# A change to a kernel

A Trainium2 kernel in Tile for eight cores. Each change is traced through the code before it is run; then its result is given, and at the end why.

## The inputs

From the reference program:

~~~python
kernel_name = 'mk_recurrent_d1_jaxref_r8_5aaa19'
_drawn_inputs = setup_float32
def setup_float32(seed: int=0):
    np.random.seed(seed)
    _w = jnp.asarray
    def _L0_attn_setup():
        import jax, jax.numpy as jnp
        import numpy as np
        KEY_DIM = 128
        SCALE = KEY_DIM ** (-0.5)
        key = jax.random.key(0)
        k1, k2, k3, k4 = jax.random.split(key, 4)
        B, S, E = (4, 256, 128)
        x = jax.random.normal(k1, (B, S, E), dtype=jnp.float32)
        WQ = jax.random.normal(k2, (KEY_DIM, E), dtype=jnp.float32) * E ** (-0.5)
        WK = jax.random.normal(k3, (KEY_DIM, E), dtype=jnp.float32) * E ** (-0.5)
        WV = jax.random.normal(k4, (KEY_DIM, E), dtype=jnp.float32) * E ** (-0.5)
        return {'x': x, 'WQ': WQ, 'WK': WK, 'WV': WV}
    _L0_attn_in = _L0_attn_setup()
    def _L0_ffn_setup():
        import jax, jax.numpy as jnp
        import numpy as np
        EPS = 1e-06
        N_EXPERTS = 8
        def _rms_norm(x, scale, eps=EPS):
            mean_sq = jnp.mean(x.astype(jnp.float32) ** 2, axis=-1, keepdims=True)
            s = scale.astype(jnp.float32) * jax.lax.rsqrt(mean_sq + eps)
            return x * s.astype(x.dtype)
        def _dist2(x, y):
            nx = jnp.sum(x ** 2, axis=-1)[..., :, None]
            ny = jnp.sum(y ** 2, axis=-1)[..., None, :]
            return nx + ny - 2.0 * (x @ y.T)
        key = jax.random.key(0)
        ks = jax.random.split(key, 5)
        dim, hidden, E = (128, 256, N_EXPERTS)
        x = jax.random.normal(ks[0], (4, 256, dim), dtype=jnp.float32)
        scale = jnp.ones((dim,), dtype=jnp.float32)
        centroids = jax.random.normal(ks[1], (E, dim), dtype=jnp.float32)
        up_w = jax.random.normal(ks[2], (E, dim, hidden * 2), dtype=jnp.float32) * dim ** (-0.5)
        down_w = jax.random.normal(ks[3], (E, hidden, dim), dtype=jnp.float32) * hidden ** (-0.5)
        return {'x': x, 'scale': scale, 'centroids': centroids, 'up_w': up_w, 'down_w': down_w}
    _L0_ffn_in = _L0_ffn_setup()
    _d = {'L0_attn_x': _L0_attn_in['x'], 'L0_attn_WQ': _L0_attn_in['WQ'], 'L0_attn_WK': _L0_attn_in['WK'], 'L0_attn_WV': _L0_attn_in['WV'], 'L0_ffn_scale': _L0_ffn_in['scale'], 'L0_ffn_centroids': _L0_ffn_in['centroids'], 'L0_ffn_up_w': _L0_ffn_in['up_w'], 'L0_ffn_down_w': _L0_ffn_in['down_w']}
    _x0 = _d['L0_attn_x']
    _d['L0_attn_x'] = jax.random.normal(jax.random.fold_in(jax.random.key(0), 1), (4, 512, 128), dtype=_x0.dtype)
    del _x0
    return _d
def setup_float32(seed=0):
    import zlib
    import numpy as np
    out = dict(_drawn_inputs(seed))
    spreads = {'L0_ffn_scale': (1.0, 0.2)}
    factors = {}
    for name, (base, spread) in spreads.items():
        noise = np.random.default_rng([zlib.crc32(name.encode()), seed]).standard_normal(out[name].shape)
        drawn = base * np.exp(spread * noise) if base else spread * noise
        out[name] = jnp.asarray(drawn.astype(out[name].dtype))
    for name, factor in factors.items():
        out[name] = (out[name] * factor).astype(out[name].dtype)
    return out
def setup_inputs():
    return {k: jnp.asarray(v).astype(jnp.bfloat16) for k, v in setup_float32(0).items()}
~~~

## The kernel

This version passes the check below.

~~~python
from contextlib import ExitStack
import concourse.bass as bass
import concourse.tile as tile
from concourse import mybir
from concourse.libnrt import PhysicalAddress
from concourse.replica_groups import get_dma_mask_from_physical
BF = mybir.dt.bfloat16
F32 = mybir.dt.float32
ALU = mybir.AluOpType
ACT = mybir.ActivationFunctionType
AX = mybir.AxisListType
NEG = -1.0e30
SCALE = 128.0 ** -0.5
def input_shard_spec():
    return {"L0_attn_x": (("core_a", "core_b"), None, None)}
def kernel(tc, ins, outs):
    nc = tc.nc
    x, out = ins["L0_attn_x"], outs[0]
    wq, wk, wv = ins["L0_attn_WQ"], ins["L0_attn_WK"], ins["L0_attn_WV"]
    scale, cent = ins["L0_ffn_scale"], ins["L0_ffn_centroids"]
    up, down = ins["L0_ffn_up_w"], ins["L0_ffn_down_w"]
    mm = nc.tensor.matmul
    dve, act, gp, pe = nc.vector, nc.scalar, nc.gpsimd, nc.tensor
    with ExitStack() as es:
        pool = es.enter_context(tc.sbuf_pool(name="sb", bufs=1))
        ps = es.enter_context(tc.psum_pool(name="ps", bufs=1))
        def sb(shape, dt, name):
            return pool.tile(shape, dt, name=name)
        def bank(tag, name, dt=F32):
            return ps.tile([128, 512 if dt == F32 else 1024], dt, name=name, tag=tag)
        def fl(ap):
            return ap.rearrange("p a b -> p (a b)")
        every = [sb([128, 8, 128], BF, f"every{i}") for i in range(2)]
        res = [sb([128, 128], BF, f"res{i}") for i in range(2)]
        with tc.manual_schedule():
            x_sb = sb([128, 4, 128], BF, "x_sb")
            cent_sb = sb([8, 128], BF, "cent_sb")
            sc_d = sb([128, 1], BF, "sc_d")
            wqk = sb([128, 2, 128], BF, "wqk")
            wv_sb = sb([128, 128], BF, "wv_sb")
            up_sb = sb([128, 8, 512], BF, "up_sb")
            dn_sb = sb([128, 8, 2, 128], BF, "dn_sb")
            nc.sync.dma_start(out=x_sb[:], in_=x.rearrange("b (p j) e -> p (b j) e", p=128))
            act.preload_act_table_set("natural_log_exp_and_others")
            act.dma_start(out=sc_d[:], in_=scale.rearrange("(d o) -> d o", o=1))
            nc.sync.dma_start(out=cent_sb[:], in_=cent[:, :])
            act.dma_start(out=wqk[:, 0, :], in_=wq[:, :])
            nc.sync.dma_start(out=wqk[:, 1, :], in_=wk[:, :])
            nc.sync.dma_start(out=up_sb[:, 0:4], in_=up[0:4].rearrange("e d h -> d e h"))
            nc.sync.dma_start(out=wv_sb[:], in_=wv[:, :])
            nc.sync.dma_start(out=up_sb[:, 4:8], in_=up[4:8].rearrange("e d h -> d e h"))
            nc.sync.dma_start(out=dn_sb[:], in_=down.rearrange("e (p k) d -> p e k d", k=2))
            one = sb([128, 128], BF, "one")
            dve.memset(one[:], 1.0)
            zero = sb([128, 128], BF, "zero")
            dve.memset(zero[:], 0.0)
            cneg = sb([128, 128], F32, "cneg")
            dve.memset(cneg[:], -1.0 / 128)
            hneg = sb([128, 128], F32, "hneg")
            dve.memset(hneg[:], -0.5)
            eps = sb([128, 2], F32, "eps")
            dve.memset(eps[:, 0:1], 1e-5)
            dve.memset(eps[:, 1:2], 1e-11)
            V = sb([128, 4, 129], BF, "V")
            dve.memset(V[:, :, 128:129], 1.0)
            vpar = dve.partition_id() % 2
            ident = sb([128, 128], BF, "ident")
            gp.affine_select(out=ident[:], in_=one[:], pattern=[[1, 128]], compare_op=ALU.is_equal, fill=0.0, base=0, channel_multiplier=-1)
            mS = sb([128, 3, 128], BF, "mS")
            mT = sb([128, 3, 128], BF, "mT")
            for k, op in ((0, ALU.is_gt), (1, ALU.is_ge)):
                gp.affine_select(out=mS[:, k], in_=zero[:], pattern=[[-1, 128]], compare_op=op, fill=NEG, base=0, channel_multiplier=1)
            cmat = sb([128, 128], F32, "cmat")
            gp.affine_select(out=cmat[:], in_=cneg[:], pattern=[[1, 128]], compare_op=ALU.not_equal, fill=1.0 - 1.0 / 128, base=0, channel_multiplier=-1)
            for k, op in ((0, ALU.is_gt), (1, ALU.is_ge)):
                gp.affine_select(out=mT[:, k], in_=zero[:], pattern=[[1, 128]], compare_op=op, fill=NEG, base=0, channel_multiplier=-1)
            scf = sb([128, 1], F32, "scf")
            gp.tensor_copy(scf[:], sc_d[:])
            own = lambda i: bass.ds(vpar + 2 * i, 1)
            xv = x_sb[:].rearrange("p (i q) d -> p i q d", q=2)
            warm_t = bank("P2", "warm")
            def warm(n, w=512, wt=None):
                for _ in range(n):
                    mm((wt or warm_t)[:, 0:w].rearrange("p (a b) -> p a b", b=128), lhsT=one[:], rhs=one[:].rearrange("p (a b) -> p a b", a=1).broadcast_to([128, w // 128, 128]), start=True, stop=True)
            warm(4)
            S = [bank(f"S{i}", f"S{i}") for i in range(2)]
            def prefill(dst, pair, kinds, n0=0):
                for n, kd in enumerate(kinds):
                    c = 128 * (n0 + n)
                    mm(dst[:, c:c + 128], lhsT=ident[:], rhs=pair[:, kd, :], start=(c == 0), stop=False, skip_group_check=True)
            xl = sb([128, 4, 128], BF, "xl")
            st = sb([128, 4, 6], F32, "st")
            mv = sb([128, 4, 2], F32, "mv")
            dve.tensor_copy(mS[:, 2], mS[:, bass.ds(vpar, 1), :])
            dve.bn_stats(out=st[:, 0], in_=x_sb[:, own(0), :])
            dve.bn_stats(out=st[:, 1], in_=x_sb[:, own(1), :])
            dve.bn_aggr(out=mv[:, 0], in_=st[:, 0])
            dve.tensor_copy(xl[:, 0:2].rearrange("p i (q d) -> p i q d", q=1), xv[:, :, bass.ds(vpar, 1), :])
            dve.bn_aggr(out=mv[:, 1], in_=st[:, 1])
            prefill(S[0], mS, (1, 0, 2, 0))
            warm(1, 256)
            p_c = bank("P0", "p_c", BF)
            pe.transpose(p_c[:, 0:8], cent_sb[:], ident[0:8, 0:8])
            warm(1, 256)
            p_x = bank("P1", "p_x", BF)
            for i in range(2):
                pe.transpose(p_x[:, 128 * i:128 * i + 128], xl[:, i], ident[:])
            c2 = sb([128, 8], F32, "c2")
            dve.tensor_tensor(c2[:], p_c[:, 0:8], sc_d[:].broadcast_to([128, 8]), ALU.mult)
            sq = sb([128, 8], F32, "sq")
            act.activation(sq[:], p_c[:, 0:8], ACT.Square)
            dve.tensor_copy(xl[:, 2:4].rearrange("p i (q d) -> p i q d", q=1), xv[:, :, bass.ds(vpar * -1 + 1, 1), :])
            lnv = sb([128, 2, 4], F32, "lnv")
            rs = sb([128, 2, 4], F32, "rs")
            act.activation(lnv[:, 1, 0:2], mv[:, 0:2, 1], ACT.Ln, bias=eps[:, 1:2], scale=1.0 + 1e-6)
            act.activation(lnv[:, 0, 0:2], mv[:, 0:2, 1], ACT.Ln, bias=eps[:, 0:1])
            act.activation(rs[:, :, 0:2], lnv[:, :, 0:2], ACT.Exp, scale=-0.5)
            xoT = sb([128, 256], BF, "xoT")
            act.copy(xoT[:], p_x[:, 0:256])
            dve.bn_stats(out=st[:, 2], in_=xl[:, 2])
            p_m = bank("P5", "p_m")
            mm(p_m[:, 0:8], lhsT=cmat[:], rhs=c2[:], start=True, stop=True)
            p_n = bank("P3", "p_n")
            mm(p_n[:, 0:8], lhsT=hneg[:], rhs=sq[:], start=True, stop=True)
            p_a = bank("P4", "p_a")
            mm(p_a[:, 0:128], lhsT=wqk[:, 0], rhs=wqk[:, 1], start=True, stop=True)
            cT = sb([128, 2, 8], BF, "cT")
            dve.bn_stats(out=st[:, 3], in_=xl[:, 3])
            dve.tensor_copy(cT[:, 0], p_m[:, 0:8])
            for i in range(2, 4):
                dve.bn_aggr(out=mv[:, i], in_=st[:, i])
            dve.tensor_tensor(cT[:, 1], p_m[:, 0:8], cT[:, 0], ALU.subtract)
            cnb = sb([128, 8], F32, "cnb")
            act.copy(cnb[:], p_n[:, 0:8])
            act.activation(lnv[:, 0, 2:4], mv[:, 2:4, 1], ACT.Ln, bias=eps[:, 0:1])
            act.activation(rs[:, 0, 2:4], lnv[:, 0, 2:4], ACT.Exp, scale=-0.5)
            A = sb([128, 128], BF, "A")
            act.copy(A[:], p_a[:, 0:128])
            xn = sb([128, 4, 128], BF, "xn")
            def norm(j):
                dve.tensor_scalar(xn[:, j], xl[:, j], mv[:, j, 0:1], rs[:, 0, j:j + 1], ALU.subtract, ALU.mult)
            xr = sb([128, 2, 128], BF, "xr")
            for i in range(2):
                gp.tensor_scalar(xr[:, i], xl[:, i], mv[:, i, 0:1], rs[:, 1, i:i + 1], ALU.subtract, ALU.mult)
            prefill(S[1], mS, (1, 1, 1, 2))
            p_l = bank("P2", "p_l")
            for i in range(2):
                for k in range(2):
                    mm(p_l[:, 8 * i:8 * i + 8], lhsT=xoT[:, 128 * i:128 * i + 128], rhs=cT[:, k], start=(k == 0), stop=(k == 1))
            lg = sb([128, 2, 8], F32, "lg")
            lmax = sb([128, 2], F32, "lmax")
            oh = sb([128, 2, 8], BF, "oh")
            norm(0)
            for i in range(2):
                dve.scalar_tensor_tensor(lg[:, i], p_l[:, 8 * i:8 * i + 8], rs[:, 1, i:i + 1], cnb[:], ALU.mult, ALU.add)
            for i in range(2):
                dve.tensor_reduce(lmax[:, i:i + 1], lg[:, i], AX.X, ALU.max)
            for i in range(2):
                dve.tensor_scalar(oh[:, i], lg[:, i], lmax[:, i:i + 1], None, ALU.is_ge)
            for j in range(1, 4):
                norm(j)
            dve.tensor_copy(mT[:, 2], mT[:, bass.ds(vpar, 1), :])
            xnT = sb([128, 4, 128], BF, "xnT")
            xrT = sb([128, 2, 128], BF, "xrT")
            wvT = sb([128, 128], BF, "wvT")
            M = sb([128, 2, 8, 128], BF, "M")
            xre = sb([128, 2, 8, 128], BF, "xre")
            zT = sb([128, 256], BF, "zT")
            def mask_mm(pm, i, e0, n):
                for k in range(n):
                    mm(pm[:, 128 * k:128 * k + 128], lhsT=oh[:, i, e0 + k:e0 + k + 1].broadcast_to([128, 128]), rhs=ident[:], start=True, stop=True)
            def mask_copy(pm, i, e0, n):
                act.copy(fl(M[:, i, e0:e0 + n]), pm[:, 0:128 * n])
            def masked_in(i, e0, n):
                s_ = slice(e0, e0 + n)
                dve.tensor_tensor(xre[:, i, s_], xrT[:, i:i + 1].broadcast_to([128, n, 128]), M[:, i, s_], ALU.mult)
            warm(3, 128, p_m)
            p_w = bank("P1", "p_w", BF)
            pe.transpose(p_w[:, 0:128], wv_sb[:], ident[:])
            p_r0 = bank("P5", "p_r0", BF)
            pe.transpose(p_r0[:, 0:128], xr[:, 0], ident[:])
            act.activation(xrT[:, 0], p_r0[:, 0:128], ACT.Copy, scale=scf[:])
            pma = bank("P3", "pma")
            pmb = bank("P4", "pmb")
            mask_mm(pma, 0, 0, 2)
            mask_mm(pmb, 0, 2, 2)
            mask_copy(pma, 0, 0, 2)
            mask_copy(pmb, 0, 2, 2)
            p_xn = bank("P0", "p_xn", BF)
            for j in range(2):
                pe.transpose(p_xn[:, 128 * j:128 * j + 128], xn[:, j], ident[:])
            act.copy(fl(xnT[:, 0:2]), p_xn[:, 0:256])
            pm1 = bank("P3", "pm1")
            mask_mm(pm1, 0, 4, 4)
            masked_in(0, 0, 2)
            masked_in(0, 2, 2)
            act.copy(wvT[:], p_w[:, 0:128])
            p_z = bank("P5", "p_z")
            mm(p_z[:, 0:256], lhsT=A[:], rhs=fl(xnT[:, 0:2]), start=True, stop=True)
            p_xt = bank("P1", "p_xt", BF)
            for j in range(2, 4):
                pe.transpose(p_xt[:, 128 * j:128 * j + 128], xn[:, j], ident[:])
            mask_copy(pm1, 0, 4, 4)
            act.copy(zT[:], p_z[:, 0:256])
            act.copy(fl(xnT[:, 2:4]), p_xt[:, 256:512])
            masked_in(0, 4, 4)
            ph = {}
            def up_proj(i, k, e0):
                for e in range(e0, e0 + 4):
                    for v in (1, 0):
                        mm(ph[i, k][:, 128 * v:128 * v + 128], lhsT=up_sb[:, e, 256 * v + k:256 * v + 256:2], rhs=xre[:, i, e], start=(e == 0 and v == 1), stop=(e == 7), skip_group_check=True)
            ph[0, 0] = bank("P0", "h00")
            up_proj(0, 0, 0)
            pm2 = bank("P4", "pm2")
            mask_mm(pm2, 1, 0, 4)
            p_r1 = bank("P2", "p_r1", BF)
            pe.transpose(p_r1[:, 0:128], xr[:, 1], ident[:])
            act.activation(xrT[:, 1], p_r1[:, 0:128], ACT.Copy, scale=scf[:])
            for i in range(2):
                mm(S[i][:], lhsT=zT[:, 128 * i:128 * i + 128], rhs=fl(xnT[:]), start=False, stop=True, skip_group_check=True)
            nmb = sb([128, 2], BF, "nmb")
            for i in range(2):
                dve.tensor_reduce(nmb[:, i:i + 1], S[i][:], AX.X, ALU.max, negate=True)
            mask_copy(pm2, 1, 0, 4)
            pm3 = bank("P1", "pm3")
            mask_mm(pm3, 1, 4, 4)
            mask_copy(pm3, 1, 4, 4)
            ph[0, 1] = bank("P5", "h01")
            up_proj(0, 1, 0)
            masked_in(1, 0, 4)
            masked_in(1, 4, 4)
            pT = sb([128, 2, 4, 128], BF, "pT")
            T = [bank(("P2", "P3")[i], f"T{i}") for i in range(2)]
            for i in range(2):
                prefill(T[i], mT, ((1, 0, 2, 0), (1, 1, 1, 2))[i])
                for j in range(4):
                    mm(T[i][:, 128 * j:128 * j + 128], lhsT=xnT[:, j], rhs=zT[:, 128 * i:128 * i + 128], start=False, stop=False, skip_group_check=True)
            up_proj(0, 0, 4)
            for i in range(2):
                for j in range(4):
                    mm(T[i][:, 128 * j:128 * j + 128], lhsT=nmb[:, i:i + 1].broadcast_to([128, 128]), rhs=ident[:], start=False, stop=True, skip_group_check=True)
                act.activation(fl(pT[:, i]), T[i][:], ACT.Exp, scale=SCALE)
            act.preload_act_table(ACT.Silu)
            up_proj(0, 1, 4)
            pv = bank("S0", "pv")
            for j in range(4):
                mm(pv[:, 128 * j:128 * j + 128], lhsT=xnT[:, j], rhs=wvT[:], start=True, stop=True)
            dve.tensor_copy(V[:, :, 0:128], pv[:].rearrange("p (a b) -> p a b", a=4))
            sg = sb([128, 2, 2, 128], BF, "sg")
            ac = sb([128, 2, 2, 128], BF, "ac")
            ae = sb([128, 2, 2, 8, 128], BF, "ae")
            py = [None, None]
            g = sb([128, 2, 128], BF, "g")
            o_sb = sb([128, 2, 128], BF, "o_sb")
            rinv = sb([128, 2], F32, "rinv")
            def masked_act(eng, i, k, e0, n):
                eng.tensor_tensor(ae[:, i, k, e0:e0 + n], ac[:, i, k:k + 1].broadcast_to([128, n, 128]), M[:, i, e0:e0 + n], ALU.mult)
            def activate(i, k):
                act.activation(sg[:, i, k], ph[i, k][:, 128:256], ACT.Silu)
                dve.tensor_tensor(ac[:, i, k], sg[:, i, k], ph[i, k][:, 0:128], ALU.mult)
                masked_act(gp, i, k, 6, 2)
                masked_act(dve, i, k, 0, 4)
                masked_act(dve, i, k, 4, 2)
            def skip_add(i):
                mm(py[i][:, 0:128], lhsT=ident[:], rhs=xn[:, i], start=True, stop=False, skip_group_check=True)
            def down_proj(i, k):
                for e in range(8):
                    mm(py[i][:, 0:128], lhsT=ae[:, i, k, e], rhs=dn_sb[:, e, k], start=False, stop=(e == 7 and k == 1), skip_group_check=True)
            def attend(i, tag):
                po = bank(tag, f"po{i}")
                for j in range(4):
                    mm(po[:, 0:129], lhsT=pT[:, i, j], rhs=V[:, j], start=(j == 0), stop=(j == 3))
                dve.reciprocal(rinv[:, i:i + 1], po[:, 128:129])
                act.activation(o_sb[:, i], po[:, 0:128], ACT.Copy, scale=rinv[:, i:i + 1])
            def finish(eng, i):
                act.activation(g[:, i], py[i][:, 0:128], ACT.Silu)
                eng.tensor_tensor(g[:, i], g[:, i], o_sb[:, i], ALU.mult)
                eng.tensor_tensor(res[i][:], g[:, i], xl[:, i], ALU.add)
            activate(0, 0)
            ph[1, 0] = bank("P4", "h10")
            up_proj(1, 0, 0)
            up_proj(1, 0, 4)
            activate(0, 1)
            ph[1, 1] = bank("P1", "h11")
            attend(0, "S1")
            up_proj(1, 1, 0)
            up_proj(1, 1, 4)
            activate(1, 0)
            attend(1, "S0")
            py[0] = bank("P0", "py0")
            skip_add(0)
            down_proj(0, 0)
            down_proj(0, 1)
            finish(dve, 0)
            activate(1, 1)
            py[1] = bank("P5", "py1")
            skip_add(1)
            down_proj(1, 0)
            down_proj(1, 1)
            finish(dve, 1)
        ov = out.rearrange("b (p i q) e -> i p b (q e)", p=128, i=2)
        with tc.collective(replica_groups=[list(range(8))], shared_outs=[t[:] for t in every], sems=2) as cc:
            for arm in tc.SwitchCoreId([mybir.EngineType.Pool, mybir.EngineType.SP], n=128):
                lgc = arm.logical
                base = lgc - lgc % 8
                r = lgc % 8
                k = int(arm)
                chip = range(k - k % 8, k - k % 8 + 8)
                dst = [q for q in chip if PhysicalAddress.from_phys(q).to_logical() == base][0]
                pa = PhysicalAddress.from_phys(dst)
                mask = get_dma_mask_from_physical(k, dst)
                n = sum(bin(get_dma_mask_from_physical(q, dst)).count("1") for q in chip)
                for i in range(2):
                    cc.remote_dma(every[i][:, r, :], res[i][:], remote_sem=cc.sems[i], pid=pa.pnc, routing_id=pa.rid, dma_engine_mask=mask)
                if r == 0:
                    for i in range(2):
                        cc.wait_inc(cc.sems[i], n, acquire=[every[i][:]])
                        nc.sync.dma_start(out=ov[i], in_=every[i][:].rearrange("p (b q) e -> p b (q e)", b=4))
~~~

## The check

Each version is built for the chip and then run in the instruction-level simulator with its race detector on. The run must end, and the outputs must be finite and agree with the reference within bounds. A version can fail by a data race, a semaphore race, a deadlock, NaN or inf, wrong values, a read of memory that it has not written, or a refusal by the build. The simulator fills memory that was never written with NaN and refuses most reads of bytes that still belong to an earlier tile. Tile gives a tile its slot at its first write; tiles of one tag take their slots in the order in which the code first writes them, while other ready work may be reordered; a deadlock over slots is found when the kernel is built.

## Change 1, to the kernel above

~~~diff
--- before.py
+++ after.py
@@ -61,19 +61,17 @@
             eps = sb([128, 2], F32, "eps")
             dve.memset(eps[:, 0:1], 1e-5)
             dve.memset(eps[:, 1:2], 1e-11)
-            V = sb([128, 4, 129], BF, "V")
-            dve.memset(V[:, :, 128:129], 1.0)
+            V = sb([128, 4, 128], BF, "V")
             vpar = dve.partition_id() % 2
             ident = sb([128, 128], BF, "ident")
             gp.affine_select(out=ident[:], in_=one[:], pattern=[[1, 128]], compare_op=ALU.is_equal, fill=0.0, base=0, channel_multiplier=-1)
             mS = sb([128, 3, 128], BF, "mS")
-            mT = sb([128, 3, 128], BF, "mT")
             for k, op in ((0, ALU.is_gt), (1, ALU.is_ge)):
                 gp.affine_select(out=mS[:, k], in_=zero[:], pattern=[[-1, 128]], compare_op=op, fill=NEG, base=0, channel_multiplier=1)
             cmat = sb([128, 128], F32, "cmat")
             gp.affine_select(out=cmat[:], in_=cneg[:], pattern=[[1, 128]], compare_op=ALU.not_equal, fill=1.0 - 1.0 / 128, base=0, channel_multiplier=-1)
-            for k, op in ((0, ALU.is_gt), (1, ALU.is_ge)):
-                gp.affine_select(out=mT[:, k], in_=zero[:], pattern=[[1, 128]], compare_op=op, fill=NEG, base=0, channel_multiplier=-1)
+            ident2 = sb([128, 128], BF, "ident2")
+            gp.tensor_scalar(ident2[:], ident[:], 2.0, None, ALU.mult)
             scf = sb([128, 1], F32, "scf")
             gp.tensor_copy(scf[:], sc_d[:])
             own = lambda i: bass.ds(vpar + 2 * i, 1)
@@ -101,7 +99,7 @@
             warm(1, 256)
             p_c = bank("P0", "p_c", BF)
             pe.transpose(p_c[:, 0:8], cent_sb[:], ident[0:8, 0:8])
-            warm(1, 256)
+            warm(1, 128)
             p_x = bank("P1", "p_x", BF)
             for i in range(2):
                 pe.transpose(p_x[:, 128 * i:128 * i + 128], xl[:, i], ident[:])
@@ -127,177 +125,190 @@
             cT = sb([128, 2, 8], BF, "cT")
             dve.bn_stats(out=st[:, 3], in_=xl[:, 3])
             dve.tensor_copy(cT[:, 0], p_m[:, 0:8])
-            for i in range(2, 4):
-                dve.bn_aggr(out=mv[:, i], in_=st[:, i])
+            dve.bn_aggr(out=mv[:, 2], in_=st[:, 2])
             dve.tensor_tensor(cT[:, 1], p_m[:, 0:8], cT[:, 0], ALU.subtract)
+            dve.bn_aggr(out=mv[:, 3], in_=st[:, 3])
             cnb = sb([128, 8], F32, "cnb")
             act.copy(cnb[:], p_n[:, 0:8])
             act.activation(lnv[:, 0, 2:4], mv[:, 2:4, 1], ACT.Ln, bias=eps[:, 0:1])
             act.activation(rs[:, 0, 2:4], lnv[:, 0, 2:4], ACT.Exp, scale=-0.5)
             A = sb([128, 128], BF, "A")
             act.copy(A[:], p_a[:, 0:128])
+            act.preload_act_table_set("exp_and_others")
             xn = sb([128, 4, 128], BF, "xn")
             def norm(j):
                 dve.tensor_scalar(xn[:, j], xl[:, j], mv[:, j, 0:1], rs[:, 0, j:j + 1], ALU.subtract, ALU.mult)
             xr = sb([128, 2, 128], BF, "xr")
             for i in range(2):
                 gp.tensor_scalar(xr[:, i], xl[:, i], mv[:, i, 0:1], rs[:, 1, i:i + 1], ALU.subtract, ALU.mult)
-            prefill(S[1], mS, (1, 1, 1, 2))
+            prefill(S[1], mS, (1, 1))
             p_l = bank("P2", "p_l")
             for i in range(2):
                 for k in range(2):
                     mm(p_l[:, 8 * i:8 * i + 8], lhsT=xoT[:, 128 * i:128 * i + 128], rhs=cT[:, k], start=(k == 0), stop=(k == 1))
+            prefill(S[1], mS, (1, 2), 2)
             lg = sb([128, 2, 8], F32, "lg")
             lmax = sb([128, 2], F32, "lmax")
             oh = sb([128, 2, 8], BF, "oh")
             norm(0)
+            norm(1)
             for i in range(2):
                 dve.scalar_tensor_tensor(lg[:, i], p_l[:, 8 * i:8 * i + 8], rs[:, 1, i:i + 1], cnb[:], ALU.mult, ALU.add)
             for i in range(2):
                 dve.tensor_reduce(lmax[:, i:i + 1], lg[:, i], AX.X, ALU.max)
             for i in range(2):
                 dve.tensor_scalar(oh[:, i], lg[:, i], lmax[:, i:i + 1], None, ALU.is_ge)
-            for j in range(1, 4):
-                norm(j)
-            dve.tensor_copy(mT[:, 2], mT[:, bass.ds(vpar, 1), :])
             xnT = sb([128, 4, 128], BF, "xnT")
             xrT = sb([128, 2, 128], BF, "xrT")
             wvT = sb([128, 128], BF, "wvT")
             M = sb([128, 2, 8, 128], BF, "M")
             xre = sb([128, 2, 8, 128], BF, "xre")
             zT = sb([128, 256], BF, "zT")
-            def mask_mm(pm, i, e0, n):
-                for k in range(n):
+            def mask_mm(tag, i, e0):
+                pm = bank(tag, f"pm{i}{e0}")
+                for k in range(4):
                     mm(pm[:, 128 * k:128 * k + 128], lhsT=oh[:, i, e0 + k:e0 + k + 1].broadcast_to([128, 128]), rhs=ident[:], start=True, stop=True)
-            def mask_copy(pm, i, e0, n):
-                act.copy(fl(M[:, i, e0:e0 + n]), pm[:, 0:128 * n])
+                return pm
+            def mask_copy(pm, i, e0):
+                act.copy(fl(M[:, i, e0:e0 + 4]), pm[:])
             def masked_in(i, e0, n):
                 s_ = slice(e0, e0 + n)
                 dve.tensor_tensor(xre[:, i, s_], xrT[:, i:i + 1].broadcast_to([128, n, 128]), M[:, i, s_], ALU.mult)
-            warm(3, 128, p_m)
-            p_w = bank("P1", "p_w", BF)
-            pe.transpose(p_w[:, 0:128], wv_sb[:], ident[:])
+            warm(4, 128, p_m)
             p_r0 = bank("P5", "p_r0", BF)
             pe.transpose(p_r0[:, 0:128], xr[:, 0], ident[:])
-            act.activation(xrT[:, 0], p_r0[:, 0:128], ACT.Copy, scale=scf[:])
-            pma = bank("P3", "pma")
-            pmb = bank("P4", "pmb")
-            mask_mm(pma, 0, 0, 2)
-            mask_mm(pmb, 0, 2, 2)
-            mask_copy(pma, 0, 0, 2)
-            mask_copy(pmb, 0, 2, 2)
+            dve.tensor_scalar(xrT[:, 0], p_r0[:, 0:128], scf[:], None, ALU.mult)
+            pm0 = mask_mm("P3", 0, 0)
             p_xn = bank("P0", "p_xn", BF)
             for j in range(2):
                 pe.transpose(p_xn[:, 128 * j:128 * j + 128], xn[:, j], ident[:])
             act.copy(fl(xnT[:, 0:2]), p_xn[:, 0:256])
-            pm1 = bank("P3", "pm1")
-            mask_mm(pm1, 0, 4, 4)
-            masked_in(0, 0, 2)
-            masked_in(0, 2, 2)
-            act.copy(wvT[:], p_w[:, 0:128])
-            p_z = bank("P5", "p_z")
+            for h in range(2):
+                dve.tensor_tensor(xre[:, 0, 2 * h:2 * h + 2], xrT[:, 0:1].broadcast_to([128, 2, 128]), pm0[:, 256 * h:256 * h + 256].rearrange("p (e t) -> p e t", e=2), ALU.mult)
+            norm(2)
+            norm(3)
+            pm1 = mask_mm("P2", 0, 4)
+            p_z = bank("P1", "p_z")
             mm(p_z[:, 0:256], lhsT=A[:], rhs=fl(xnT[:, 0:2]), start=True, stop=True)
-            p_xt = bank("P1", "p_xt", BF)
-            for j in range(2, 4):
-                pe.transpose(p_xt[:, 128 * j:128 * j + 128], xn[:, j], ident[:])
-            mask_copy(pm1, 0, 4, 4)
-            act.copy(zT[:], p_z[:, 0:256])
-            act.copy(fl(xnT[:, 2:4]), p_xt[:, 256:512])
+            mask_copy(pm1, 0, 4)
             masked_in(0, 4, 4)
+            act.activation(zT[:], p_z[:, 0:256], ACT.Copy, scale=SCALE)
             ph = {}
             def up_proj(i, k, e0):
                 for e in range(e0, e0 + 4):
                     for v in (1, 0):
                         mm(ph[i, k][:, 128 * v:128 * v + 128], lhsT=up_sb[:, e, 256 * v + k:256 * v + 256:2], rhs=xre[:, i, e], start=(e == 0 and v == 1), stop=(e == 7), skip_group_check=True)
-            ph[0, 0] = bank("P0", "h00")
+            ph[0, 0] = bank("P4", "h00")
             up_proj(0, 0, 0)
-            pm2 = bank("P4", "pm2")
-            mask_mm(pm2, 1, 0, 4)
+            for j in range(2, 4):
+                pe.transpose(p_xn[:, 128 * j:128 * j + 128], xn[:, j], ident[:])
+            act.copy(fl(xnT[:, 2:4]), p_xn[:, 256:512])
+            ph[0, 1] = bank("P5", "h01")
+            up_proj(0, 1, 0)
+            pm2 = mask_mm("P1", 1, 0)
             p_r1 = bank("P2", "p_r1", BF)
             pe.transpose(p_r1[:, 0:128], xr[:, 1], ident[:])
+            pe.transpose(p_r1[:, 128:256], wv_sb[:], ident[:])
+            for i in range(2):
+                mm(S[i][:], lhsT=zT[:, 128 * i:128 * i + 128], rhs=fl(xnT[:]), start=False, stop=True, skip_group_check=True)
+            nm = sb([128, 2], F32, "nm")
+            dve.tensor_reduce(nm[:, 0:1], S[0][:], AX.X, ALU.max, negate=True)
+            mask_copy(pm2, 1, 0)
             act.activation(xrT[:, 1], p_r1[:, 0:128], ACT.Copy, scale=scf[:])
-            for i in range(2):
-                mm(S[i][:], lhsT=zT[:, 128 * i:128 * i + 128], rhs=fl(xnT[:]), start=False, stop=True, skip_group_check=True)
-            nmb = sb([128, 2], BF, "nmb")
-            for i in range(2):
-                dve.tensor_reduce(nmb[:, i:i + 1], S[i][:], AX.X, ALU.max, negate=True)
-            mask_copy(pm2, 1, 0, 4)
-            pm3 = bank("P1", "pm3")
-            mask_mm(pm3, 1, 4, 4)
-            mask_copy(pm3, 1, 4, 4)
-            ph[0, 1] = bank("P5", "h01")
-            up_proj(0, 1, 0)
+            act.activation(wvT[:], p_r1[:, 128:256], ACT.Copy, scale=0.25)
+            mask_copy(pm0, 0, 0)
             masked_in(1, 0, 4)
-            masked_in(1, 4, 4)
-            pT = sb([128, 2, 4, 128], BF, "pT")
-            T = [bank(("P2", "P3")[i], f"T{i}") for i in range(2)]
-            for i in range(2):
-                prefill(T[i], mT, ((1, 0, 2, 0), (1, 1, 1, 2))[i])
-                for j in range(4):
-                    mm(T[i][:, 128 * j:128 * j + 128], lhsT=xnT[:, j], rhs=zT[:, 128 * i:128 * i + 128], start=False, stop=False, skip_group_check=True)
+            dve.tensor_reduce(nm[:, 1:2], S[1][:], AX.X, ALU.max, negate=True)
             up_proj(0, 0, 4)
-            for i in range(2):
-                for j in range(4):
-                    mm(T[i][:, 128 * j:128 * j + 128], lhsT=nmb[:, i:i + 1].broadcast_to([128, 128]), rhs=ident[:], start=False, stop=True, skip_group_check=True)
-                act.activation(fl(pT[:, i]), T[i][:], ACT.Exp, scale=SCALE)
-            act.preload_act_table(ACT.Silu)
             up_proj(0, 1, 4)
-            pv = bank("S0", "pv")
-            for j in range(4):
-                mm(pv[:, 128 * j:128 * j + 128], lhsT=xnT[:, j], rhs=wvT[:], start=True, stop=True)
-            dve.tensor_copy(V[:, :, 0:128], pv[:].rearrange("p (a b) -> p a b", a=4))
-            sg = sb([128, 2, 2, 128], BF, "sg")
+            pm3 = mask_mm("P3", 1, 4)
+            tg = sb([128, 2, 2, 128], F32, "tg")
+            ug = sb([128, 2, 2, 128], F32, "ug")
             ac = sb([128, 2, 2, 128], BF, "ac")
             ae = sb([128, 2, 2, 8, 128], BF, "ae")
             py = [None, None]
-            g = sb([128, 2, 128], BF, "g")
+            tf = sb([128, 2, 128], BF, "tf")
+            gf = sb([128, 2, 128], BF, "gf")
             o_sb = sb([128, 2, 128], BF, "o_sb")
+            rsum = sb([128, 2], F32, "rsum")
             rinv = sb([128, 2], F32, "rinv")
+            pr = sb([128, 2, 4, 128], BF, "pr")
+            pT = sb([128, 2, 4, 128], BF, "pT")
+            def tanh_g(i, k):
+                act.activation(tg[:, i, k], ph[i, k][:, 128:256], ACT.Tanh, scale=0.5)
             def masked_act(eng, i, k, e0, n):
                 eng.tensor_tensor(ae[:, i, k, e0:e0 + n], ac[:, i, k:k + 1].broadcast_to([128, n, 128]), M[:, i, e0:e0 + n], ALU.mult)
             def activate(i, k):
-                act.activation(sg[:, i, k], ph[i, k][:, 128:256], ACT.Silu)
-                dve.tensor_tensor(ac[:, i, k], sg[:, i, k], ph[i, k][:, 0:128], ALU.mult)
+                dve.scalar_tensor_tensor(ug[:, i, k], tg[:, i, k], 1.0, ph[i, k][:, 128:256], ALU.add, ALU.mult)
+                dve.tensor_tensor(ac[:, i, k], ug[:, i, k], ph[i, k][:, 0:128], ALU.mult)
                 masked_act(gp, i, k, 6, 2)
                 masked_act(dve, i, k, 0, 4)
                 masked_act(dve, i, k, 4, 2)
+            def softmax_exp(i):
+                act.activation(fl(pr[:, i]), S[i][:], ACT.Exp, bias=nm[:, i:i + 1], accum_out=rsum[:, i:i + 1])
+            def p_transpose(i, tag):
+                pp = bank(tag, f"pp{i}", BF)
+                for j in range(4):
+                    pe.transpose(pp[:, 128 * j:128 * j + 128], pr[:, i, j], ident[:])
+                return pp
             def skip_add(i):
-                mm(py[i][:, 0:128], lhsT=ident[:], rhs=xn[:, i], start=True, stop=False, skip_group_check=True)
+                mm(py[i][:, 0:128], lhsT=ident2[:], rhs=xn[:, i], start=True, stop=False, skip_group_check=True)
             def down_proj(i, k):
                 for e in range(8):
                     mm(py[i][:, 0:128], lhsT=ae[:, i, k, e], rhs=dn_sb[:, e, k], start=False, stop=(e == 7 and k == 1), skip_group_check=True)
-            def attend(i, tag):
-                po = bank(tag, f"po{i}")
+            def attend(i):
+                po = bank(f"S{i}", f"po{i}")
                 for j in range(4):
-                    mm(po[:, 0:129], lhsT=pT[:, i, j], rhs=V[:, j], start=(j == 0), stop=(j == 3))
-                dve.reciprocal(rinv[:, i:i + 1], po[:, 128:129])
+                    mm(po[:, 0:128], lhsT=pT[:, i, j], rhs=V[:, j], start=(j == 0), stop=(j == 3))
+                return po
+            def attend_out(i, po):
                 act.activation(o_sb[:, i], po[:, 0:128], ACT.Copy, scale=rinv[:, i:i + 1])
-            def finish(eng, i):
-                act.activation(g[:, i], py[i][:, 0:128], ACT.Silu)
-                eng.tensor_tensor(g[:, i], g[:, i], o_sb[:, i], ALU.mult)
-                eng.tensor_tensor(res[i][:], g[:, i], xl[:, i], ALU.add)
+            def finish(i):
+                act.activation(tf[:, i], py[i][:, 0:128], ACT.Tanh, scale=0.25)
+                dve.scalar_tensor_tensor(gf[:, i], tf[:, i], 1.0, py[i][:, 0:128], ALU.add, ALU.mult)
+                dve.tensor_tensor(gf[:, i], gf[:, i], o_sb[:, i], ALU.mult)
+                dve.tensor_tensor(res[i][:], gf[:, i], xl[:, i], ALU.add)
+            tanh_g(0, 0)
+            tanh_g(0, 1)
+            mask_copy(pm3, 1, 4)
             activate(0, 0)
-            ph[1, 0] = bank("P4", "h10")
+            pv = bank("P0", "pv")
+            for j in range(4):
+                mm(pv[:, 128 * j:128 * j + 128], lhsT=xnT[:, j], rhs=wvT[:], start=True, stop=True)
+            softmax_exp(0)
+            act.copy(fl(V[:]), pv[:])
+            softmax_exp(1)
+            masked_in(1, 4, 4)
+            ph[1, 0] = bank("P1", "h10")
             up_proj(1, 0, 0)
             up_proj(1, 0, 4)
+            tanh_g(1, 0)
             activate(0, 1)
-            ph[1, 1] = bank("P1", "h11")
-            attend(0, "S1")
+            pp0 = p_transpose(0, "P2")
+            ph[1, 1] = bank("P3", "h11")
             up_proj(1, 1, 0)
             up_proj(1, 1, 4)
+            act.copy(fl(pT[:, 0]), pp0[:, 0:512])
+            tanh_g(1, 1)
             activate(1, 0)
-            attend(1, "S0")
-            py[0] = bank("P0", "py0")
+            dve.reciprocal(rinv[:], rsum[:])
+            pp1 = p_transpose(1, "P0")
+            po0 = attend(0)
+            act.copy(fl(pT[:, 1]), pp1[:, 0:512])
+            py[0] = bank("P4", "py0")
             skip_add(0)
             down_proj(0, 0)
             down_proj(0, 1)
-            finish(dve, 0)
             activate(1, 1)
+            attend_out(0, po0)
+            po1 = attend(1)
+            attend_out(1, po1)
             py[1] = bank("P5", "py1")
             skip_add(1)
             down_proj(1, 0)
+            finish(0)
             down_proj(1, 1)
-            finish(dve, 1)
+            finish(1)
         ov = out.rearrange("b (p i q) e -> i p b (q e)", p=128, i=2)
         with tc.collective(replica_groups=[list(range(8))], shared_outs=[t[:] for t in every], sems=2) as cc:
             for arm in tc.SwitchCoreId([mybir.EngineType.Pool, mybir.EngineType.SP], n=128):
~~~

### Trace

1. The diff in order.
 - V shrinks from [128,4,129] to [128,4,128] and its ones column goes; mT and its two selects go; `ident2` = 2·ident is added on GpSimd.
 - One warm matmul narrows from 256 to 128 columns.
 - `bn_aggr` for slots 2 and 3 is split around the cT subtraction. `preload_act_table_set("exp_and_others")` is added after the last Exp of rs.
 - The S[1] prefill splits into columns 0:256 and 256:512, with p_l between. `norm(1)` moves earlier, `norm(2)` and `norm(3)` later.
 - Masks become pm0, pm1, pm2, pm3 on tags P3, P2, P1, P3. `xre[:,0,0:4]` is made straight from PSUM. zT carries SCALE and wvT carries 0.25.
 - T, nmb and the Silu preload go. New are nm, rsum, pr, pp0/pp1 and Tanh in place of Silu.
 - The tail is reordered; the collective is unchanged.

2. Removed names. V[:, :, 128:129] was read only by `mm(po[:, 0:129]...)`, now `po[:, 0:128]` against `V[:, j]` of 128 columns. The divisor now comes from `accum_out=rsum[:, i:i + 1]`. mT, nmb, T, sg, g, p_w, pma and pmb have no remaining reader in the new text. `fl(V[:])` is 512 wide, equal to pv.

3. Does the split prefill clear earlier columns? `start=(c == 0)` with n0=2 gives c=256 and 384, so start is False for both. The first call has c=0 (True) and 128 (False). The Trainium skill's PSUM page says that `first_mm` clears the written bits of the whole bank. Here that occurs once, in bank S1, before all its other writes. The p_l matmuls between use P2. Columns 256 and 384 find clear bits and overwrite, then the S matmul with start=False adds. The kinds remain 1,1,1,2.

4. Tag chains, each bank holding one tile at a time.
 - P0: p_c, p_xn, pv, pp1.
 - P1: p_x, p_z, pm2, h10.
 - P2: warm, p_l, pm1, p_r1, pp0.
 - P3: p_n, pm0, pm3, h11.
 - P4: p_a, h00, py0.
 - P5: p_m, p_r0, h01, py1.
 - S0: S0, po0. S1: S1, po1.

 Is any successor written before its predecessor's last reader in the text? pm3 follows `mask_copy(pm0, 0, 0)`. h11 follows `mask_copy(pm3, 1, 4)`. pv follows the copy of p_xn[:,256:512]. pp1 follows `act.copy(fl(V[:]), pv[:])`. py0 follows `activate(0, 0)`, and py1 follows `activate(0, 1)`. po0 and po1 follow both `softmax_exp` calls. `warm(4, 128, p_m)` comes after both cT reads and before p_r0. No chain runs backwards.

5. Can the in-order engines form a cycle? The tight region is traced.
 - PE: p_r0, pm0, two p_xn transposes, pm1, p_z, h00 experts 0-3, two more transposes, h01 experts 0-3, pm2, p_r1, S.
 - DVE: xrT[0], two xre halves, norm 2 and 3, masked_in(0,4,4), max of S0.
 - ACT: xnT 0:2, copy pm1, zT, xnT 2:4, copy pm2, xrT[1], wvT, copy pm0.

 h00 needs the xre halves, which need pm0 and p_r0, both earlier on PE. The later transposes need norm 2 and 3, which wait on statistics alone. masked_in(0,4,4) needs the pm1 copy, before zT on ACT. The max of S0 waits for S, whose inputs do not need it. DVE then takes masked_in(1,0,4), which needs ACT's pm2 copy and xrT[1], neither dependent on later DVE work. PE's `up_proj(0, 0, 4)` needs masked_in(0,4,4), already earlier. No cycle is found.

6. The same check in the tail. exp(0) needs nm[0], and exp(1) needs nm[1], both earlier on DVE. tanh_g(1,0) needs h10, which needs masked_in(1,4,4) after mask_copy(pm3); that copy precedes both exps on ACT. h10 is issued before pp0, pp0 needs pr[0], and tanh_g(1,1) needs h11, issued before pp1. attend(0) waits on the pT[0] copy, earlier on ACT. The pT[1] copy needs pp1, issued before attend(0). `finish(0)` stands after down_proj(1,0) in the text but only reads py0, complete by then. This closes.

7. Do two engines read one bank unordered? pm0 is read by DVE for xre and later by ACT. h00 on PE waits on those DVE reads, the transposes 2 and 3 follow on PE, and ACT's copy of them precedes its pm0 copy, so a chain exists. S0 is read by the DVE max and by ACT's Exp, joined through nm. h00 and py are read by ACT's Tanh and then by DVE through tg or tf. p_xn columns 256:512 are written after p_z, which itself waits for ACT's read of columns 0:256. Each pair is joined by data.

8. First writes of moved reads. M[:,0,0:4] now comes from the late `mask_copy(pm0, 0, 0)`, before masked_act(0,·). M[:,0,4:8] comes from pm1, M[:,1] from pm2 and pm3; pm3's copy precedes masked_in(1,4,4). `rinv` reads both rsum columns after both exps. xnT is complete before S and pv. p_r1 columns 128:256 receive the wv transpose before the wvT copy. pr is written whole before each transpose, and pp columns 0:512 are all written.

9. Operand legality. The xre product has xrT in SBUF and pm0 in PSUM; ug and gf likewise have one PSUM input each, within the PSUM page's limit for VectorE. GpSimd touches only ident, ident2, xr, scf and ae/ac/M, all SBUF. `p_r0` is read by DVE as bf16, which that page allows. nm and rsum are F32 [128,1] columns. Transposes of bf16 go to bf16 tiles at unit step with even counts.

10. Arithmetic. ug = (1+tanh(g/2))·g = 2·silu(g), so down_proj yields twice the FFN; `ident2` doubles the skip, giving py = 2y. tf = tanh(py/4) = tanh(y/2); (1+tf)·py = 4·silu(y). wvT·0.25 quarters o, so the product is silu(y)·o. The softmax takes S = SCALE·score + mask, with mask -1e30, and bias minus the row maximum: exponents are at most 0 and the sum is at least about 1. The unscaled Exp call matches zT's scaling. tf in bf16 has an absolute rounding error of at most about 0.002 before the product, small beside x. pr[query, key] transposed gives pT[key, query], with key blocks in xl order as in V.

11. Tables. After the preload, ACT uses Copy, Exp and Tanh; the ScalarE page lists exp, tanh and the cheap functions in `exp_and_others`. All Ln calls precede it. SBUF growth is a few KiB of small tiles.

12. Weighing: no fault survived. The riskiest new access is ACT's late read of pm0 after DVE, with pm3 reusing P3; `mask_copy(pm0, 0, 0)` standing before `pm3 = mask_mm("P3", 1, 4)` closes it. The remaining doubt lies in builder checks on `accum_out` and the table name, which the printed lines do not decide. The forecast is a pass.

Verdict before the run: it passes the check (chance of passing: 84 in 100).

### Result

The version passed the check.

## Why change 1 passed

A near version was refused by the build:

~~~text
AssertionError: scalar_tensor_tensor: in0 and in1 cannot both be in PSUM; an instruction reads at most one non-scalar input from PSUM (copy one to SBUF first)
~~~

From that version to this one:

~~~diff
--- before.py
+++ after.py
@@ -152,4 +152,5 @@
             oh = sb([128, 2, 8], BF, "oh")
             norm(0)
+            norm(1)
             for i in range(2):
                 dve.scalar_tensor_tensor(lg[:, i], p_l[:, 8 * i:8 * i + 8], rs[:, 1, i:i + 1], cnb[:], ALU.mult, ALU.add)
@@ -158,5 +159,4 @@
             for i in range(2):
                 dve.tensor_scalar(oh[:, i], lg[:, i], lmax[:, i:i + 1], None, ALU.is_ge)
-            norm(1)
             xnT = sb([128, 4, 128], BF, "xnT")
             xrT = sb([128, 2, 128], BF, "xrT")
@@ -178,4 +178,5 @@
             p_r0 = bank("P5", "p_r0", BF)
             pe.transpose(p_r0[:, 0:128], xr[:, 0], ident[:])
+            dve.tensor_scalar(xrT[:, 0], p_r0[:, 0:128], scf[:], None, ALU.mult)
             pm0 = mask_mm("P3", 0, 0)
             p_xn = bank("P0", "p_xn", BF)
@@ -184,9 +185,7 @@
             act.copy(fl(xnT[:, 0:2]), p_xn[:, 0:256])
             for h in range(2):
-                in0 = p_r0[:, 0:128].rearrange("p (o t) -> p o t", o=1).broadcast_to([128, 2, 128])
-                dve.scalar_tensor_tensor(xre[:, 0, 2 * h:2 * h + 2], in0, scf[:], pm0[:, 256 * h:256 * h + 256].rearrange("p (e t) -> p e t", e=2), ALU.mult, ALU.mult)
+                dve.tensor_tensor(xre[:, 0, 2 * h:2 * h + 2], xrT[:, 0:1].broadcast_to([128, 2, 128]), pm0[:, 256 * h:256 * h + 256].rearrange("p (e t) -> p e t", e=2), ALU.mult)
             norm(2)
             norm(3)
-            act.activation(xrT[:, 0], p_r0[:, 0:128], ACT.Copy, scale=scf[:])
             pm1 = mask_mm("P2", 0, 4)
             p_z = bank("P1", "p_z")
~~~

The change could most easily break where it takes the expert masks straight from PSUM to make `xre`. The near version fed `p_r0[:, 0:128]` and `pm0[:, 256 * h:256 * h + 256]`, both PSUM banks, as the two tensor inputs of one `dve.scalar_tensor_tensor`. The build refused it: "in0 and in1 cannot both be in PSUM". That is the deciding rule. It is given by the message, and the Trainium skill's PSUM page agrees: a VectorE instruction takes at most one tensor input from PSUM. By that page a second one reads as zeros with no error on the chip (not run here).

This version first evacuates the transposed block with `dve.tensor_scalar(xrT[:, 0], p_r0[:, 0:128], scf[:], None, ALU.mult)`, which has one PSUM tensor and an SBUF pointer scalar. The product then reads `xrT[:, 0:1]` from SBUF and only `pm0` from PSUM. The same line replaces the later ScalarE write of `xrT[:, 0]`, so `masked_in(0, 4, 4)` still finds it written. The other new two-input VectorE reads of `ph` and `py` pair one PSUM tensor with `tg`, `ug` or `tf` in SBUF.

The trace in hindsight. The forecast was right. Step 9 decided it: it names xrT in SBUF and pm0 in PSUM and the limit of one PSUM input.

Step 6 is false in "only reads py0": `finish(0)` also reads `o_sb[:, 0]` and `xl[:, 0]`; `attend_out(0, po0)` comes earlier in the text, so the conclusion holds.

Step 5 is too strong in "which wait on statistics alone": norm 2 and 3 also read `xl`, and on DVE they stand behind the two xre halves, which need pm0 and p_r0. Both are earlier on PE than the later transposes, so there is still no cycle.

Step 7 is too strong in "Each pair is joined by data": the chains it gives for pm0 and p_xn also rest on the order of work on PE and, for pm0, on ACT.

Step 9 is false in "GpSimd touches only ident, ident2, xr, scf and ae/ac/M": it also touches `one`, `zero`, `mS`, `cneg`, `cmat`, `sc_d`, `xl`, `mv` and `rs`, all SBUF.

The pass settles step 12's doubts about `accum_out` and the table name for the build and the simulator.

To carry over. When a change lets a two-input VectorE instruction read a matmul or transpose result straight from PSUM, check which memory each tensor input lives in, and that at most one is PSUM.
